# A change to a kernel

A Trainium2 kernel in raw Bass. Each change is traced through the code before it is run; then its result is given, and at the end why.

## The inputs

From the reference program:

~~~python
kernel_name = 'mk_flamingo_gated_d2_seqx_r4_1c288c'
~~~

The reference program's inputs, by name, type and shape:

~~~text
x: float32 [2, 512, 256]
ctx_768: float32 [2, 1024, 192]
mask_BxS2_bk0: bool [2, 1024]
g_xattn: float32 [2]
g_ffn: float32 [2]
L0_xattn_ln_x_g: float32 [192]
L0_xattn_ln_x_b: float32 [192]
L0_xattn_ln_l_g: float32 [256]
L0_xattn_ln_l_b: float32 [256]
L0_xattn_qn_g: float32 [64]
L0_xattn_kn_g: float32 [64]
L0_xattn_Wq: float32 [256, 256]
L0_xattn_Wkv: float32 [512, 192]
L0_xattn_Wlkv: float32 [512, 256]
L0_xattn_Wo: float32 [256, 256]
L0_xattn_bo: float32 [256]
L0_ffn_k0: bool [512, 1024]
L0_ffn_k1: bool [1024, 1024]
L0_ffn_k2: bool [1024, 256]
L0_ffn_s0: float32 []
L0_ffn_s1: float32 []
L0_ffn_s2: float32 []
L1_xattn_Wq: float32 [256, 1024]
L1_xattn_Wk: float32 [192, 1024]
L1_xattn_Wv: float32 [192, 1024]
L1_xattn_Wo: float32 [1024, 256]
L1_xattn_bo: float32 [256]
L1_ffn_gate_w: float32 [16, 256]
L1_ffn_gate_bias: float32 [16]
L1_ffn_w1: float32 [16, 192, 256]
L1_ffn_w2: float32 [16, 256, 192]
L1_ffn_w3: float32 [16, 192, 256]
L1_ffn_ws1: float32 [192, 256]
L1_ffn_ws2: float32 [256, 192]
L1_ffn_ws3: float32 [192, 256]
~~~

## The kernel

This version passes the check below. Parts that the changes do not touch are left out, as marked.

~~~python
from contextlib import ExitStack
import concourse.bass as bass
from concourse import mybir
from concourse.alu_op_type import AluOpType as ALU
F32 = mybir.dt.float32
F32R = mybir.dt.float32r
U8 = mybir.dt.uint8
U32 = mybir.dt.uint32
ACT = mybir.ActivationFunctionType
AX = mybir.AxisListType
P = 128
NB, S, D = 2, 512, 256
KT = D // P
TT = S // P
NCTX, DC = 1024, 192
DC1 = DC - P
CT = NCTX // P
DH = 64
NK0 = NCTX + S
NK1 = NCTX
HG = 4
NG1 = 1024 // DH // HG
UNITS = 16
BLOCKS = UNITS // 2
FF = 1024
MT = FF // P
# ... lines 27 to 29 left out
SCALE = DH ** -0.5
# ... lines 31 to 36 left out
CTX_BANKS = [3, 4, 2, 5]
# ... lines 38 to 44 left out
R_LN, R_W, R_XC = 0, 4096, 10240
R_AT = 2048
R_ATT0 = 14336
R_ATT1 = 18432
R_COLS = 40960
# ... lines 50 to 57 left out
def program(nc, stack, x_d, ctx_d, ctxT_d, mask_d, cst_d, bo_d, gbias_d, w0_d, k0_d, k1_d, k2_d, w1_d,
            gw_d, we_d, eye_d, ones_d, iota_d, out_d, comb_d):
    def sb(name, shape, dt=F32):
        return stack.enter_context(nc.sbuf_tensor(name, shape, dt))
    def sem(name):
        return stack.enter_context(nc.semaphore(name))
    R = sb("R", [P, R_COLS], F32R)
# ... lines 65 to 81 left out
    LNH0 = R[:, R_LN:R_LN + 1024].rearrange("p (k n) -> p k n", k=KT)
    LNL0 = R[:, R_LN + 1024:R_LN + 2048].rearrange("p (k n) -> p k n", k=KT)
    LNH = R[:, R_LN:R_LN + 2048].rearrange("p (k n) -> p k n", k=KT)
    LNL = R[:, R_LN + 2048:R_LN + 4096].rearrange("p (k n) -> p k n", k=KT)
    XC0 = [R[:, R_XC + 2048 * j:R_XC + 2048 * (j + 1)].rearrange("p (k n) -> p k n", k=2) for j in range(2)]
    XC1 = [R[:, R_XC + 4096 * j:R_XC + 4096 * (j + 1)].rearrange("p (k n) -> p k n", k=2) for j in range(2)]
    zero = R[:, 9728:9728 + P]
    pair1_keys = [FA[:, 2560:3072], FA[:, 3584:4096]]
    WH = R[:, R_W:R_W + W0_COLS]
    WL = R[:, R_W + W0_COLS:R_W + 2 * W0_COLS]
    xn = [FA[:, 1536 + D * t:1536 + D * (t + 1)] for t in range(TT)]
    late0 = [FA[:, 2048 + D * t:2048 + D * (t + 1)] for t in range(TT)]
    late1 = [FA[:, 2048:2304], FA[:, 2304:2560], FA[:, 3584:3840], FA[:, 3840:4096]]
    early = [wst[:, 1536:1792], wst[:, 1792:2048], xs[:, 0:256], xs[:, 256:512]]
    latent_aff = [[FA[:, 2560:3072], FA[:, 3072:3584]], [FA[:, 3584:4096], FA[:, 1024:1536]]]
    ctx_v = [buf[:, 0:CT * DC].rearrange("p (t n) -> p t n", t=CT) for buf in (FA, wst)]
    ctx_aff = [[FB[:, 1792 + 512 * kt:2304 + 512 * kt] for kt in range(2)],
               [FA[:, 1536 + 512 * kt:2048 + 512 * kt] for kt in range(2)]]
    PS = stack.enter_context(nc.psum_tensor("PS", [P, 8, 512], F32))
    class Attention:
        def __init__(self, layer):
            self.layer = layer
            nk = NK0 if layer == 0 else NK1
            self.nk, self.kt, self.ng, self.nb = nk, nk // P, nk // 512, nk // 512
            at = R_ATT0 if layer == 0 else R_ATT1
            def take(cols):
                nonlocal at
                at += cols
# ... lines 110 to 116 stand in the diff
                self.at = [[take(1024).rearrange("p (j n) -> p j n", j=2) for _ in range(2)]] * NB
            else:
                self.at = [[R[:, at_b + 1024 * j:at_b + 1024 * (j + 1)].rearrange("p (j n) -> p j n", j=2)
                            for j in range(2)] for at_b in (R_AT, R_XC)]
            self.probs = FA[:, 0:2 * nk].rearrange("p (r n) -> p r n", r=2)
            self.tmp = FA[:, 3072:3584].rearrange("p (r n) -> p r n", r=2)
            self.wo = (W0 if layer == 0 else W1)["wo"]
            self.score = [PS[:, 3 * r:3 * r + self.nb, :].rearrange("p b n -> p (b n)") for r in range(2)]
        def turn(self, u, g_):
            if g_ == 0:
                return PS[:, 6, :]
            return PS[:, 2, :] if self.layer == 1 else PS[:, 3 * (u % 2) + g_, :]
    L0, L1 = Attention(0), Attention(1)
    halves = [(slice(0, DH), slice(DH, P)), (slice(DH, P), slice(0, DH))]
    def key_block(i):
# ... lines 132 to 138 stand in the diff
    mask8 = FB[:, NK0:NK0 + 256].bitcast(U8)
    at32 = FB[:, 1792:2816].rearrange("p (j n) -> p j n", j=2)
    h1 = [R[:, 18432 + 8192 * j:18432 + 8192 * (j + 1)].rearrange("p (k n) -> p k n", k=MT) for j in range(2)]
    fw0 = R[:, 34816:36864].rearrange("p (k n) -> p k n", k=KT)
    fw1 = R[:, 36864:38912].rearrange("p (r k n) -> p r k n", r=2, k=MT)
    fh2 = R[:, 38912:40960].rearrange("p (r j n) -> p r j n", r=2, j=2)
    fw2 = R[:, 9216:9728].rearrange("p (r n) -> p r n", r=2)
    hf = FA[:, 0:1024].rearrange("p (r n) -> p r n", r=2)
    k0b = FA[:, 2560:3584].bitcast(U8).rearrange("p (k n) -> p k n", k=4)
    k12b = FB[:, 2048:2688].bitcast(U8).rearrange("p (r n) -> p r n", r=2)
    ew = [[R[:, R_W + 1536 * r + 768 * j:R_W + 1536 * r + 768 * (j + 1)] for j in range(2)] for r in range(2)]
    eh = R[:, 18432:20480].rearrange("p (r j n) -> p r j n", r=2, j=2)
    gw = [R[:, 9856 + 32 * j:9888 + 32 * j].rearrange("p (k n) -> p k n", k=KT) for j in range(2)]
    est = wst[:, 0:1536].rearrange("p (r n) -> p r n", r=2)
    silu = FA[:, 0:1024].rearrange("p (r n) -> p r n", r=2)
    hcomb = FA[:, 1024:2048].rearrange("p (r n) -> p r n", r=2)
    hful = FA[:, 2560:3584].rearrange("p (r n) -> p r n", r=2)
    comb = FB[:, 0:2048].rearrange("p (r n) -> p r n", r=2)
    gst = wst[:, 1536:1568]
    RT = FB[:, 2048:2816]
    comb_rows = [xs[0:E, :], FA[0:E, 3584:4096]]
    names = (
        "x_in0 x_in1 ctx_in mask_in cst_in bo_in w0_in0 w0_in1 w1_in k0_in k1_in0 k1_in1 ctxT_in0 ctxT_in1 gw_in we_in0 we_in1 comb_in0 comb_in1 "
        "comb_out stores zeroed gates bo_gated bo_added w0_split maskbias_ready "
        "ln_var ln_std ln_xn ln_turned ln_aff ln_hi ln_lo cx_var cx_std cx_xn cx_turned cx_aff cx_hi cx_lo "
        "qk0_done qk0_raw qk0_sq qk0_ss qk0_norm qk0_rr qk0_spread qk0_rb qk0_scaled qk0_hi qk0_lo qk0_lo_pool v0_done v0_hi v0_lo "
        "scored_context scored maxed expd turned p_hi p_lo pv_done o_tmp o_sum rsum rspread rbc at_norm at_hi at_lo wo_done x_att "
# ... lines 166 to 172 stand in the diff
            eng.wait_ge(s[name], value)
    class Steps:
        def __init__(self, eng, name):
            self.eng, self.sem, self.base, self.n = eng, s[name], 0, 0
        def __call__(self, ins):
            self.n += 1
            ins.then_inc(self.sem, 1)
        def wait(self):
            self.eng.wait_ge(self.sem, self.base + self.n)
    mm = nc.tensor.matmul
    eye_ap = eye[:, :]
    def three(pairs):
        out = []
        for (ah, al), (bh, bl) in pairs:
            out += [(ah, bh), (al, bh), (ah, bl)]
        return out
    def group(out, passes, skip=False):
        for n, (a, b) in enumerate(passes):
            last = mm(out, a, b, start=(n == 0), stop=(n == len(passes) - 1), skip_group_check=skip)
        return last
    def wcol(layer, name, kt, width, a, b):
        off = (W0 if layer == 0 else W1)[name] + kt * width
        return off + a, off + b
    def wpair(layer, name, kt, width, a, b, rows=P):
        lo, hi = wcol(layer, name, kt, width, a, b)
        return WH[0:rows, lo:hi], WL[0:rows, lo:hi]
    def context_passes(layer, name, width, a, b, xc, c, z, weights_first):
# ... lines 200 to 206 stand in the diff
    def _(sp):
        sp.sem_inc(s["f3_done"], AHEAD_F3)
        sp.sem_inc(s["e_y"], AHEAD_Y)
        sp.sem_inc(s["g_done"], AHEAD_G)
        sp.dma_start(x[:, 0:TT, :], x_d[0].rearrange("(t p) n -> p t n", p=P)).then_inc(s["x_in0"], 16)
        sp.dma_start(cst[:, 0:NC_], cst_d).then_inc(s["cst_in"], 16)
        sp.dma_start(eye[:, :], eye_d).then_inc(s["cst_in"], 16)
        sp.dma_start(cst[:, 20:36], gbias_d.partition_broadcast(P)).then_inc(s["cst_in"], 16)
        sp.dma_start(cst[:, 36:52], iota_d.partition_broadcast(P)).then_inc(s["cst_in"], 16)
        sp.dma_start(half_ones[:, :], ones_d).then_inc(s["cst_in"], 16)
        sp.dma_start(ctx_v[0], ctx_d[0].rearrange("(t p) n -> p t n", p=P)).then_inc(s["ctx_in"], 16)
        sp.dma_start(wst[:, 0:CHUNK], w0_d[:, 0:CHUNK]).then_inc(s["w0_in0"], 16)
        sp.dma_start(wst[:, CHUNK:2 * CHUNK], w0_d[:, CHUNK:2 * CHUNK]).then_inc(s["w0_in1"], 16)
        sp.dma_start(mask8, mask_d[0:1, :].partition_broadcast(P)).then_inc(s["mask_in"], 16)
        sp.dma_start(x[:, TT:2 * TT, :], x_d[1].rearrange("(t p) n -> p t n", p=P)).then_inc(s["x_in1"], 16)
        sp.dma_start(bo[:, :], bo_d[0:1, :].partition_broadcast(P)).then_inc(s["bo_in"], 16)
        sp.wait_ge(s["w0_split"], 1)
        sp.dma_start(wst[:, 0:CHUNK], w0_d[:, 2 * CHUNK:3 * CHUNK]).then_inc(s["w0_in0"], 16)
        sp.wait_ge(s["w0_split"], 3)
        sp.dma_start(ctx_v[1], ctx_d[1].rearrange("(t p) n -> p t n", p=P)).then_inc(s["ctx_in"], 16)
        sp.wait_ge(s["maskbias_ready"], 1)
        sp.dma_start(mask8, mask_d[1:2, :].partition_broadcast(P)).then_inc(s["mask_in"], 16)
        sp.wait_ge(s["bo_added"], NB)
        sp.dma_start(bo[:, :], bo_d[1:2, :].partition_broadcast(P)).then_inc(s["bo_in"], 16)
        sp.wait_ge(s["turned"], 2 * UNITS * L0.ng)
# ... lines 232 to 237 left out
        def context_load(c):
            kt, h = c // 2, c % 2
            for to in ((0,) if kt == 0 else (0, DC1)):
                rows = P if kt == 0 else DC1
# ... lines 242 to 252 left out
        for m in range(2, MT):
# ... lines 254 to 288 left out
        for t in range(NB * TT):
            sp.wait_ge(s["out_ready"], t + 1)
# ... lines 291 to 293 left out
    def _(pool):
        step = Steps(pool, "pool_step")
        g = nc.gpsimd
        def split(hi, lo, src):
            step(g.tensor_scalar(hi, src, 1.0, 0.0, ALU.mult, ALU.add))
            step.wait()
            return g.tensor_tensor(lo, src, hi.bitcast(F32), ALU.subtract)
        def pair1_low(C, count):
            for n in range(2):
                pool.wait_ge(s["pj_hi"], count + n)
                for h, (rows, other) in enumerate(halves):
                    cols = slice(512 * n, 512 * n + 512)
                    g.tensor_tensor(L1.k[other, 2 + h, cols], pair1_keys[n][rows, :], L1.k[rows, 2 + h, cols].bitcast(F32),
                                    ALU.subtract).then_inc(s["k_lo"], 1)
                    pool.wait_ge(s["k_lo"], 4 * (C - 2) + 2 * n + h + 1)
        def stack_low(c, n):
            return g.tensor_scalar(WH[DC1:P, c:c + n], WL[DC1:P, c:c + n].bitcast(F32), 1.0, 0.0, ALU.mult, ALU.add)
        def copy_queries(L, C, count):
            name = "qk0_hi" if L.layer == 0 else "pj_hi"
            pool.wait_ge(s[name], count)
            for slot in range(HG):
                rows, other = halves[slot % 2]
                pool.sem_inc(s["pool_free"], 1)
                g.tensor_scalar(L.q[other, slot, :], L.q[rows, slot, :].bitcast(F32), 1.0, 0.0, ALU.mult,
# ... lines 318 to 323 stand in the diff
            last = split(WH[:, c * CHUNK:(c + 1) * CHUNK], WL[:, c * CHUNK:(c + 1) * CHUNK], src)
            if c == W0["kv"] // CHUNK + 1:
                step(last)
                step.wait()
                last = stack_low(W0["kv"] + 512, 512)
            last.then_inc(s["w0_split"], 1)
            if c == W0["kv"] // CHUNK + 1:
                pool.wait_ge(s["w0_split"], c + 1)
        for b in range(NB):
            pool.wait_ge(s["ln_xn"], 2 * b + 1)
            pool.wait_ge(s["bo_gated"], 1)
            for t in range(TT):
                last = g.tensor_tensor(x[:, b * TT + t, :], x[:, b * TT + t, :], bo[:, :], ALU.add)
            last.then_inc(s["bo_added"], 1)
            pool.wait_ge(s["cx_hi"], 4 * b + 4)
            pool.wait_ge(s["bo_added"], b + 1)
            g.tensor_scalar(XC0[0][DC1:P, 1, :], XC0[0][0:DC1, 1, :].bitcast(F32), 1.0, 0.0, ALU.mult,
# ... lines 341 to 346 stand in the diff
                pool.wait_ge(s["qk0_lo_pool"], 8 * b + i + 1)
        pool.wait_ge(s["at_lo"], 4)
        pool.wait_ge(s["wo_done"], 4)
        g.memset(zero.bitcast(F32), 0.0).then_inc(s["zeroed"], 1)
        for m in range(MT):
            pool.wait_ge(s[f"k1_in{m % 2}"], 32 * (m // 2 + 1))
            if m >= 2:
                pool.wait_ge(s["f3_done"], AHEAD_F3 + 2 * m - 2)
            step(g.tensor_scalar(fw1[:, m % 2].rearrange("p k n -> p (k n)"), k12b[:, m % 2, 0:FF], 2.0, -1.0, ALU.mult, ALU.add))
            step.wait()
            g.tensor_scalar(fw2[:, m % 2], k12b[:, m % 2, FF:FF + D], 2.0, -1.0, ALU.mult, ALU.add).then_inc(s["fw1_ready"], 1)
            if m == 1:
                for c in range(4):
                    kt, h = c // 2, c % 2
                    pool.wait_ge(s[f"ctxT_in{h}"], 16 if kt == 0 else 48)
                    cols = slice(1024 * h, 1024 * h + 1024)
                    split(XC1[0][:, kt, cols], XC1[1][:, kt, cols], FB[:, cols]).then_inc(s["xc_lo"], 1)
                pool.wait_ge(s["w1_in"], 16)
                n = W1["wo"]
                step(split(WH[:, 0:n], WL[:, 0:n], wst[:, 0:n]))
                step.wait()
                stack_low(W1["k"] + 256, 256)
                stack_low(W1["v"] + 256, 256).then_inc(s["w1q_split"], 1)
                pool.wait_ge(s["w1q_split"], 1)
                split(WH[:, n:W1_COLS], WL[:, n:W1_COLS], wst[:, n:W1_COLS]).then_inc(s["w1o_split"], 1)
        for b in range(NB):
            pool.wait_ge(s["ln_xn"], 2 * NB + NB + b + 1)
            pool.wait_ge(s["bo_gated"], 2)
# ... lines 375 to 381 stand in the diff
            copy_queries(L1, 2 * i + 1, 28 * i - 14 + 2)
            pair1_low(2 * i + 1, 28 * i - 14 + 5)
            pool.wait_ge(s["w1_in"], 16 * i + 16)
            pool.wait_ge(s["pj_done"], 28 * i)
            n = W1["wo"]
            pool.sem_inc(s["pool_free"], 1)
            g.tensor_scalar(WH[:, 0:n], wst[:, 0:n], 1.0, 0.0, ALU.mult, ALU.add).then_inc(s["pool_step"], 1)
            pool.wait_ge(s["pool_step"], step.n + 3 * (i - 1) + 1)
            g.tensor_tensor(WL[:, 0:n], wst[:, 0:n], WH[:, 0:n].bitcast(F32), ALU.subtract).then_inc(s["pool_step"], 1)
            pool.wait_ge(s["pool_step"], step.n + 3 * (i - 1) + 2)
            pool.sem_inc(s["pool_free"], 1)
            stack_low(W1["k"] + 256, 256)
            stack_low(W1["v"] + 256, 256).then_inc(s["w1q_split"], 1)
            pool.wait_ge(s["w1q_split"], i + 1)
            copy_queries(L1, 2 * i + 2, 28 * i + 2)
            pair1_low(2 * i + 2, 28 * i + 5)
            pool.wait_ge(s["wo_done"], 4 + 4 * i)
            pool.sem_inc(s["pool_free"], 1)
            g.tensor_scalar(WH[:, n:W1_COLS], wst[:, n:W1_COLS], 1.0, 0.0, ALU.mult, ALU.add).then_inc(s["pool_step"], 1)
            pool.wait_ge(s["pool_step"], step.n + 3 * (i - 1) + 3)
            g.tensor_tensor(WL[:, n:W1_COLS], wst[:, n:W1_COLS], WH[:, n:W1_COLS].bitcast(F32),
                            ALU.subtract).then_inc(s["w1o_split"], 1)
            pool.wait_ge(s["w1o_split"], i + 1)
        step.n += 3 * (NG1 - 1)
        copy_queries(L1, 2 * NG1 + 1, 28 * NG1 - 14 + 2)
# ... lines 407 to 409 left out
        split(gw[0].rearrange("p k n -> p (k n)"), gw[1].rearrange("p k n -> p (k n)"), gst).then_inc(s["gw_split"], 1)
# ... lines 411 to 413 left out
        with pool.Fori(0, ET // 2) as i:
            for r in range(2):
                pool.wait_ge(s[f"we_in{r}"], 16 * i + 16)
                if r == 1:
                    pool.wait_ge(s["wo_done"], 4 + 4 * NG1)
                pool.wait_ge(s["g_done"], AHEAD_G + 4 * i + 2 * r - 2)
                pool.sem_inc(s["pool_free"], 1)
                g.tensor_scalar(ew[r][0][:, 0:512], est[:, r, 0:512], 1.0, 0.0, ALU.mult, ALU.add).then_inc(s["pool_step"], 1)
                pool.wait_ge(s["pool_step"], base + 4 * i + 2 * r + 1)
                g.tensor_tensor(ew[r][1][:, 0:512], est[:, r, 0:512], ew[r][0][:, 0:512].bitcast(F32),
                                ALU.subtract).then_inc(s["e_split_in"], 1)
                pool.wait_ge(s["e_y"], AHEAD_Y + 4 * i + 2 * r - 2)
                pool.sem_inc(s["pool_free"], 1)
                g.tensor_scalar(ew[r][0][:, 512:768], est[:, r, 512:768], 1.0, 0.0, ALU.mult, ALU.add).then_inc(s["pool_step"], 1)
                pool.wait_ge(s["pool_step"], base + 4 * i + 2 * r + 2)
                g.tensor_tensor(ew[r][1][:, 512:768], est[:, r, 512:768], ew[r][0][:, 512:768].bitcast(F32),
                                ALU.subtract).then_inc(s["e_split_out"], 1)
    @block.tensor
    def _(pe):
        def ln_turn(n, banks, tokens=xn):
            pe.wait_ge(s["ln_xn"], n)
            for kt in range(KT):
                for t in range(TT):
                    last = nc.tensor.transpose(PS[:, banks[kt], t * P:t * P + P], tokens[t][:, kt * P:kt * P + P], eye_ap)
            last.then_inc(s["ln_turned"], 1)
        def scores(L, C, u, n):
# ... lines 440 to 446 stand in the diff
                pe.wait_ge(s["p_lo"], G0 + L.ng * (u - 2) + n + 1)
# ... lines 448 to 454 stand in the diff
                last.then_inc(s["scored_context"], 1)
        def attention(L, b, C, filler=None):
            U0, K0 = UNITS * C, BLOCKS * C
            G0 = L.ng * UNITS * C if L.layer == 0 else 32 * C + 32
            def turn(u, g_):
                G = G0 + L.ng * u + g_
                if g_ == 0:
                    pe.wait_ge(s["expd"], U0 + u + 1)
                if L.layer == 1 or g_ == 0:
                    first(pe, "p_lo", G - L.ng + 1)
                out = L.turn(u, g_)
                for i in range(4):
                    c = (4 * g_ + i) * P
                    last = nc.tensor.transpose(out[:, i * P:i * P + P], L.probs[:, u % 2, c:c + P], eye_ap)
                last.then_inc(s["turned"], 1)
            def values(k, half):
                hd = 2 * (k // 4) + k % 2
                if half == 0:
                    pe.wait_ge(s["p_lo"], G0 + L.ng * (2 * k + 2))
                    first(pe, "o_sum", K0 + k)
                n = L.kt // 2
                for kt in range(half * n, half * n + n):
                    for j in range(2):
                        last = mm(PS[:, 7, 0:256], L.v[:, kt, hd, :], L.pt[j][:, k % 2, kt, :],
                                  start=(kt == 0 and j == 0), stop=(kt == L.kt - 1 and j == 1))
                if half == 1:
                    last.then_inc(s["pv_done"], 1)
            if L.layer == 0:
                pe.wait_ge(s["q_twice"], HG * C + HG)
# ... lines 484 to 489 stand in the diff
                    for n in range(L.nb):
                        scores(L, C, u, n)
            first(pe, "x_att", 2 * C - 1)
            for u in range(UNITS + 2):
                if u < UNITS:
                    for g_ in range(L.ng):
                        turn(u, g_)
                if L.layer == 0 and u + 2 == UNITS // 2:
                    pe.wait_ge(s["qk0_lo"], 8 * b + 8)
                    pe.wait_ge(s["qk0_lo_pool"], 8 * b + 8)
                if L.layer == 1 and u + 2 == UNITS // 2:
                    pe.wait_ge(s["k_lo"], 4 * (C - 1))
                if u + 2 < UNITS:
                    scores(L, C, u + 2, 0)
                    if L.layer == 1:
                        scores(L, C, u + 2, 1)
                elif filler:
                    filler(u)
                if u == 2:
                    first(pe, "x_att", 2 * C)
                    if L.layer == 1:
                        pe.wait_ge(s["ln_lo"], 4 * NB + 4)
                if u >= 2:
                    values(u // 2 - 1, u % 2)
                if u + 2 < UNITS and L.layer == 0:
# ... lines 515 to 523 left out
        def out_project(L, b, C):
            pe.wait_ge(s["at_lo"], 2 * C + 2)
            for w in range(2):
                for e in range(2):
                    tt = 2 * w + e
                    pairs = [(tuple(L.at[b][j][:, p, tt * P:tt * P + P] for j in range(2)),
                              (WH[:, L.wo + p * D:L.wo + p * D + D], WL[:, L.wo + p * D:L.wo + p * D + D]))
                             for p in range(2)]
                    last = group(PS[:, 6 + w, e * D:e * D + D], three(pairs))
                last.then_inc(s["wo_done"], 1)
        pe.wait_ge(s["cst_in"], 80)
        def context_turn(b, gg):
            pe.wait_ge(s["cx_xn"], b + 1)
            for kt in range(2):
                rows = P if kt == 0 else DC1
                for t in range(4):
                    last = nc.tensor.transpose(PS[0:rows, CTX_BANKS[2 * gg + kt], t * P:t * P + P],
                                               ctx_v[b][:, 4 * gg + t, kt * P:kt * P + rows], eye_ap)
                last.then_inc(s["cx_turned"], 1)
        ln_turn(2, LN_BANKS[0])
        context_turn(0, 0)
        context_turn(0, 1)
        for b in range(NB):
            pe.wait_ge(s["ln_lo"], 2 * b + 2)
# ... lines 548 to 553 stand in the diff
                    last = mm(PS[:, 4, i * 8 + tt * 2:i * 8 + tt * 2 + 2],
                              FB[:, 1792 + 512 * (i % 2) + tt * P:1792 + 512 * (i % 2) + tt * P + P],
                              half_ones[:, :], start=True, stop=True)
                last.then_inc(s["qk0_ss"], 1)
            lat = [(LNH0[:, kt, :], LNL0[:, kt, :]) for kt in range(KT)]
            for i in range(8):
                if i >= 4:
                    pe.wait_ge(s["qk0_sq"], 8 * b + i - 3)
                if i < 2:
                    passes = three([(wpair(0, "q", kt, 256, i * P, i * P + P), lat[kt]) for kt in range(KT)])
                else:
                    p, n = (i - 2) // 3, (i - 2) % 3
                    if n < 2:
                        passes = context_passes(0, "kv", 512, p * P, p * P + P, XC0, n * 512, n * 512 + 512, True)
                    else:
                        passes = three([(wpair(0, "lkv", kt, 512, p * P, p * P + P), lat[kt]) for kt in range(KT)])
                group(PS[:, i % 4, :], passes).then_inc(s["qk0_done"], 1)
                if i >= 1:
                    square_sums(i - 1)
            square_sums(7)
            def value_tile(t):
                if t >= 3:
                    pe.wait_ge(s["v0_lo"], 12 * b + t - 2)
                if t < CT:
                    passes = context_passes(0, "kv", 512, 256, 512, XC0, t * P, t * P + P, False)
# ... lines 579 to 595 left out
            def next_norm(u):
                if u == UNITS:
                    pe.wait_ge(s["p_lo"], L0.ng * (UNITS * b + UNITS - 1))
                    ln_turn(2 * NB + b, LN_BANKS[0], early)
            attention(L0, b, b, next_norm)
            pe.wait_ge(s["p_lo"], L0.ng * UNITS * (b + 1))
# ... lines 602 to 607 left out
            out_project(L0, b, b)
        pe.wait_ge(s["fw0_ready"], KT)
        for j in range(2 * MT):
            h, m = j // MT, j % MT
# ... lines 612 to 624 left out
        pe.wait_ge(s["f_lo"], 2 * MT)
        def ffn2(j, m, r, h):
            if h == 0:
                pe.wait_ge(s["fw1_ready"], m + 1)
            pe.wait_ge(s["f_act"], 2 * MT + j - 3)
            passes = [(fw1[:, r, kt, :], X[:, kt, h * 512:h * 512 + 512]) for kt in range(MT) for X in h1]
            group(PS[:, (2 * r + h) % 4, :], passes).then_inc(s["f2_done"], 1)
        def ffn3(j, r, h):
            pe.wait_ge(s["f_lo"], 2 * MT + j + 1)
# ... lines 634 to 640 left out
        with pe.Fori(0, MT // 2 - 1) as i:
# ... lines 642 to 644 left out
        base = 2 * MT - 4
        for c in range(4):
            if c < 3:
                ffn2(base + c + 1, MT - 2 + (c + 1) // 2, (c + 1) // 2, (c + 1) % 2)
# ... lines 649 to 674 left out
        def heads(g_, more):
            for b in range(NB):
# ... lines 677 to 686 left out
                attention(L1, b, C, next_projections if nxt else None)
# ... lines 688 to 696 left out
                    pe.wait_ge(s["at_norm"], 2 * C + 2)
                    project(1 - b, J1, range(8, 14))
                else:
                    pe.wait_ge(s["gw_split"], 1)
                    router(0)
                if b == 0:
                    pe.wait_ge(s["w1o_split"], g_ + 1)
                out_project(L1, b, C)
                if nxt:
                    first_scores(C + 1, J1, 1)
        def first_scores(C, J1, u):
            if u == 0:
                pe.wait_ge(s["q_twice"], HG * C + HG)
            pe.wait_ge(s["pj_lo"], J1 + (14 if u else 6))
            for n in range(L1.nb):
                scores(L1, C, u, n)
        pe.wait_ge(s["w1q_split"], 1)
        pe.wait_ge(s["xc_lo"], 4)
        pe.wait_ge(s["f_act"], 4 * MT)
        project(0, 0, range(12), FIRST_ORDER, FIRST_BANKS)
        pe.wait_ge(s["pj_lo"], 10)
        ln_turn(3 * NB + 1, LN_BANKS[0])
        pe.wait_ge(s["ln_lo"], 4 * NB + 2)
# ... lines 720 to 725 stand in the diff
        with pe.Fori(0, NG1 - 1) as g_:
            heads(g_, True)
        heads(NG1 - 1, False)
        def zero_banks(w):
            return mm(PS[:, w, :], zero, LNH[:, 0, 0:512], start=True, stop=False, skip_group_check=True)
        def gate_up(j, tile, r, h):
            if h == 0:
                pe.wait_ge(s["e_split_in"], tile + 1)
            first(pe, "e_full", j - 1)
            for part in (1, 0):
                c = part * 256
                pairs = [((ew[r][0][:, c + kt * P:c + kt * P + P], ew[r][1][:, c + kt * P:c + kt * P + P]),
                          (LNH[:, kt, h * 512:h * 512 + 512], LNL[:, kt, h * 512:h * 512 + 512]))
                         for kt in range(KT)]
                group(PS[:, 2 * h + part, :], three(pairs)).then_inc(s["g_done" if part == 0 else "u_done"], 1)
        def down(j, tile, r, h):
            if h == 0:
                pe.wait_ge(s["e_split_out"], tile + 1)
            pe.wait_ge(s["e_lo"], j + 1)
            for tt in range(TT):
                T = TT * h + tt
                for a, w in three([((eh[:, h, 0, tt * P:tt * P + P], eh[:, h, 1, tt * P:tt * P + P]),
                                    (ew[r][0][:, 512:768], ew[r][1][:, 512:768]))]):
# ... lines 749 to 786 left out
    def _(act):
        a_ = nc.scalar.activation
        col = {n: cst[:, i:i + 1] for i, n in enumerate(CONST)}
        def ln_root(n, cols=TT):
            act.wait_ge(s["ln_var"], n)
            a_(rstd[:, 8:8 + cols], rstd[:, 0:cols], ACT.Sqrt).then_inc(s["ln_std"], 1)
# ... lines 793 to 796 left out
        def exp(L, C, u):
            U0 = UNITS * C
            G0 = L.ng * UNITS * C if L.layer == 0 else 32 * C + 32
# ... lines 800 to 806 left out
        def attention(L, b, C, filler=None):
            U0, K0 = UNITS * C, BLOCKS * C
            G0 = L.ng * UNITS * C if L.layer == 0 else 32 * C + 32
            def out_copy(k):
# ... lines 811 to 813 left out
                a_(L.tmp[DH * h:DH * h + DH, k % 2, :], PS[0:DH, 7, 0:256], ACT.Copy).then_inc(s["o_tmp"], 1)
            if L.layer == 0:
# ... lines 816 to 846 left out
        def context(b, i):
            gg, kt = i // 2, i % 2
            rows = P if kt == 0 else DC1
            act.wait_ge(s["cx_turned"], 4 * b + i + 1)
            first(act, "cx_lo", 4 * b + i - 1)
            src = PS[0:rows, CTX_BANKS[i], :]
            gain = dict(bias=col[f"ln_x_b{kt}"][0:rows], scale=col[f"ln_x_g{kt}"][0:rows])
            a_(ctx_aff[b][kt][0:rows, :], src, ACT.Identity, **gain).then_inc(s["cx_aff"], 1)
            a_(XC0[0][0:rows, kt, gg * 512:gg * 512 + 512], src, ACT.Identity, **gain).then_inc(s["cx_hi"], 1)
# ... lines 856 to 861 left out
        for b in range(NB):
# ... lines 863 to 876 left out
            def value_hi(t):
                act.wait_ge(s["v0_done"], 12 * b + t + 1)
                a_(L0.v[:, t, :, 0:DH], PS[:, 5 + t % 3, 0:256].rearrange("p (h c) -> p h c", h=HG),
# ... lines 880 to 882 left out
            for i in range(8):
                value_hi(3 + i)
                act.wait_ge(s["qk0_scaled"], 8 * b + i + 1)
                p, cols = key_block(i)
                for h, (rows, other) in enumerate(halves):
                    last = a_((L0.q if i < 2 else L0.k)[rows, 2 * p + h, cols], FA[rows, 512 * i:512 * i + 512], ACT.Copy)
# ... lines 889 to 898 left out
            attention(L0, b, b, next_norm)
            out_hi(L0, b, b)
# ... lines 901 to 903 left out
        for j in range(2 * MT):
# ... lines 905 to 912 left out
        with act.Fori(0, MT // 2) as i:
            for c in range(4):
                act.wait_ge(s["f2_done"], 4 * i + c + 1)
                act.wait_ge(s["f_lo"], 2 * MT + 4 * i + c - 1)
                a_(hf[:, c % 2, :], PS[:, c, :], ACT.Relu, scale=tg[:, 5:6]).then_inc(s["f_act"], 1)
        def project_hi(C, J0, jobs, order=range(14), banks=PROJ_BANKS):
            for n in jobs:
                j = order[n]
                act.wait_ge(s["pj_done"], J0 + n + 1)
                src = PS[:, banks[n], :]
                if j < 6:
                    for h, (rows, other) in enumerate(halves):
                        if j < 2:
                            ins = a_(L1.q[rows, 2 * j + h, :], src[rows, :], ACT.Copy, scale=SCALE)
                        else:
                            p, c = (j - 2) // 2, (j - 2) % 2 * 512
                            ins = a_(L1.k[rows, 2 * p + h, c:c + 512], src[rows, :], ACT.Copy)
                else:
                    ins = a_(L1.v[:, j - 6, :, 0:DH], src[:, 0:256].rearrange("p (h c) -> p h c", h=HG), ACT.Copy)
                if j in (4, 5):
                    first(act, "k_lo", 4 * (C - 2))
                    ins = a_(pair1_keys[j - 4], src, ACT.Copy)
                ins.then_inc(s["pj_hi"], 1)
        def heads(g_, more):
            for b in range(NB):
# ... lines 938 to 945 left out
                attention(L1, b, C, next_projections if nxt else next_norm)
                if nxt:
                    project_hi(C + 1, J1, range(4, 10))
                    exp(L1, C + 1, 0)
                else:
                    ln_split(3 * NB + 1, 0, LNH)
                out_hi(L1, b, C)
# ... lines 953 to 960 left out
        exp(L1, NB, 0)
# ... lines 962 to 982 left out
    def _(dve):
        step = Steps(dve, "dve_step")
        v = nc.vector
        def inc(ins, name):
            ins.then_inc(s[name], 1)
        def statistics(src, tiles, means, var, inv):
            for t in range(tiles):
                last = v.bn_stats(st6[:, t, :], src(t))
# ... lines 991 to 999 left out
        def norm_statistics(src):
            inc(statistics(src, TT, mv, rstd[:, 4:8], rstd[:, 0:TT]), "ln_var")
        def norm_apply(n, src, dst=xn):
            dve.wait_ge(s["ln_std"], n)
            for t in range(TT):
                last = v.tensor_scalar(dst[t], src(t), mv[:, t, 0:1], rstd[:, 8 + t:9 + t], ALU.subtract, ALU.mult)
            inc(last, "ln_xn")
        def norm(n, src, dst=xn):
            norm_statistics(src)
            norm_apply(n, src, dst)
# ... lines 1010 to 1020 left out
        def split_norm(n, b, banks=None):
            for kt in range(KT):
                dve.wait_ge(s["ln_hi"], 2 * (n - 1) + kt + 1)
                cols = slice(b * S, b * S + S)
                inc(v.tensor_tensor(LNL[:, kt, cols], PS[:, (banks or LN_BANKS[b])[kt], :], LNH[:, kt, cols].bitcast(F32), ALU.subtract), "ln_lo")
        def maximum(L, C, u):
            U0 = UNITS * C
            r = u % 2
            if L.layer == 0:
# ... lines 1030 to 1042 left out
        def attention(L, b, C, filler=None):
            U0, K0 = UNITS * C, BLOCKS * C
            G0 = L.ng * UNITS * C if L.layer == 0 else 32 * C + 32
            def split(u):
                for g_ in range(L.ng):
                    dve.wait_ge(s["p_hi"], G0 + L.ng * u + g_ + 1)
                    hi, lo = (L.pt[j][:, (u // 2) % 2, 4 * g_:4 * g_ + 4, (u % 2) * P:(u % 2) * P + P] for j in range(2))
                    turned = L.turn(u, g_).rearrange("p (t n) -> p t n", t=4)
                    inc(v.tensor_tensor(lo, turned, hi.bitcast(F32), ALU.subtract), "p_lo")
            def out_sum(k):
# ... lines 1053 to 1056 left out
                rows = slice(DH * h, DH * h + DH)
                inc(v.tensor_tensor(at32[rows, p, qh * 256:qh * 256 + 256], PS[DH:P, 7, 0:256], L.tmp[rows, k % 2, :],
                                    ALU.add), "o_sum")
            def spread_sums():
# ... lines 1061 to 1064 left out
                for p in range(2):
                    for qh in range(2):
                        src = rr[:, 8 * p + 4 * qh:8 * p + 4 * qh + 4].rearrange("p (h q) -> p q h", h=2)
                        dst = FA[:, 512 * p + 256 * qh:512 * p + 256 * qh + 256].rearrange("p (q h c) -> p q h c", q=2, h=2)
                        last = v.tensor_copy(dst, src.unsqueeze(3).to_broadcast([P, 2, 2, DH]))
                    inc(last, "rspread")
            if L.layer == 0:
                maximum(L, C, 0)
            for u in range(UNITS + 3):
# ... lines 1074 to 1077 left out
                if u < UNITS:
                    split(u)
# ... lines 1080 to 1092 left out
        def out_add(L, b, C):
            first(dve, "x_att", 2 * C)
            for w in range(2):
                dve.wait_ge(s["wo_done"], 2 * C + w + 1)
                xt = x[:, b * TT + 2 * w:b * TT + 2 * w + 2, :].rearrange("p t n -> p (t n)")
                inc(v.scalar_tensor_tensor(xt, PS[:, 6 + w, :], tg[:, L.layer:L.layer + 1], xt, ALU.mult, ALU.add), "x_att")
# ... lines 1099 to 1105 left out
        step(v.tensor_scalar(tg[:, 7:8], cst[:, q_:q_ + 1], SCALE, None, ALU.mult))
# ... lines 1107 to 1111 left out
        def context_lo(b, i):
            gg, kt = i // 2, i % 2
            rows = P if kt == 0 else DC1
            cols = slice(gg * 512, gg * 512 + 512)
            dve.wait_ge(s["cx_hi"], 4 * b + i + 1)
            inc(v.tensor_tensor(XC0[1][0:rows, kt, cols], ctx_aff[b][kt][0:rows, :],
                                XC0[0][0:rows, kt, cols].bitcast(F32), ALU.subtract), "cx_lo")
# ... lines 1119 to 1134 left out
        for b in range(NB):
# ... lines 1136 to 1154 left out
            def value_lo(t):
                dve.wait_ge(s["v0_hi"], 12 * b + t + 1)
                inc(v.tensor_tensor(L0.v[:, t, :, DH:P], PS[:, 5 + t % 3, 0:256].rearrange("p (h c) -> p h c", h=HG),
                                    L0.v[:, t, :, 0:DH].bitcast(F32), ALU.subtract), "v0_lo")
            def spread(i):
# ... lines 1160 to 1162 left out
                inc(v.tensor_copy(FB[:, c:c + 512].rearrange("p (n c) -> p n c", c=DH),
                                  rr[:, 8 * i:8 * i + 8].unsqueeze(2).to_broadcast([P, 8, DH])), "qk0_spread")
# ... lines 1165 to 1189 left out
            attention(L0, b, b, next_norm)
            out_norm(L0, b)
            out_lo(L0, b, b)
# ... lines 1193 to 1200 left out
            out_add(L0, b, b)
        dve.wait_ge(s["x_att"], 4)
        norm(2 * NB + 2, x_tiles(1))
        def ffn_split(j, r, hi, lo):
# ... lines 1205 to 1207 left out
            inc(v.tensor_tensor(lo, hf[:, r, :], hi.bitcast(F32), ALU.subtract), "f_lo")
        for j in range(2 * MT):
            h, m = j // MT, j % MT
            if j == 6:
                split_norm(NB + 2, 1)
            ffn_split(j, j % 2, h1[0][:, m, h * 512:h * 512 + 512], h1[1][:, m, h * 512:h * 512 + 512])
        with dve.Fori(0, MT // 2) as i:
            for c in range(4):
                dve.wait_ge(s["f3_done"], AHEAD_F3 + 4 * i + c - 1)
                ffn_split(2 * MT + 4 * i + c, c % 2, fh2[:, c % 2, 0, :], fh2[:, c % 2, 1, :])
        def x_update(gate, name, banks=range(4)):
            for w in banks:
                xt = x[:, 2 * w:2 * w + 2, :].rearrange("p t n -> p (t n)")
                last = v.scalar_tensor_tensor(xt, PS[:, 4 + w, :], tg[:, gate:gate + 1], xt, ALU.mult, ALU.add)
                if name == "out_ready":
                    last.then_inc(s[name], 2)
            return last
        def project_lo(J0, jobs, order=range(14), banks=PROJ_BANKS):
            for n in jobs:
                j = order[n]
                dve.wait_ge(s["pj_hi"], J0 + n + 1)
                if j in (4, 5):
                    dve.wait_ge(s["pj_lo"], J0 + n)
                    dve.sem_inc(s["pj_lo"], 1)
                    continue
                src = PS[:, banks[n], :]
# ... lines 1234 to 1240 stand in the diff
                            ins = v.tensor_tensor(L1.k[other, 2 * p + h, cols], src[rows, :],
                                                  L1.k[rows, 2 * p + h, cols].bitcast(F32), ALU.subtract)
                else:
                    ins = v.tensor_tensor(L1.v[:, j - 6, :, DH:P], src[:, 0:256].rearrange("p (h c) -> p h c", h=HG),
                                          L1.v[:, j - 6, :, 0:DH].bitcast(F32), ALU.subtract)
                inc(ins, "pj_lo")
        def heads(g_, more):
            for b in range(NB):
                C = 2 * g_ + b + 2
                nxt = b == 0 or more
                J1 = 28 * g_ + 14 * (b + 1)
                def next_projections(u):
                    project_lo(J1, {UNITS: range(2), UNITS + 1: range(2, 4)}.get(u, ()))
                def next_norm(u):
                    if u == 1:
                        dve.wait_ge(s["x_att"], 2 * C)
                        norm_statistics(x_tiles(0))
                    elif u == 4:
                        dve.wait_ge(s["k_lo"], 4 * (C - 1))
                        norm_apply(4 * NB + 1, x_tiles(0), late0)
                attention(L1, b, C, next_projections if nxt else next_norm)
                if not nxt:
                    split_norm(3 * NB + 1, 0)
                if nxt:
                    project_lo(J1, range(4, 6))
                out_norm(L1, C)
                if nxt:
                    project_lo(J1, range(6, 8))
                    maximum(L1, C + 1, 0)
                    project_lo(J1, range(8, 10))
                out_lo(L1, b, C)
                if nxt:
                    project_lo(J1, range(10, 14))
                out_add(L1, b, C)
        dve.wait_ge(s["bo_in"], 32)
        inc(v.tensor_scalar(bo[:, :], bo[:, :], tg[:, 1:2], None, ALU.mult), "bo_gated")
        def ffn_out(b):
            dve.wait_ge(s["f3_done"], AHEAD_F3 + 2 * MT - 1 + b)
# ... lines 1279 to 1292 left out
        maximum(L1, NB, 0)
# ... lines 1294 to 1324 left out
        def do(ins):
            step(ins)
# ... lines 1327 to 1393 left out
        for b in range(NB):
            dve.wait_ge(s["e_y"], AHEAD_Y + 2 * ET - 1 + b)
            x_update(3, "out_ready", range(2 * b, 2 * b + 2))
def kernel(**inputs):
# ... lines 1398 to 1401 left out
    def pack(*parts):
        out = []
        for w in parts:
            rows, cols = w.shape
            tiles = -(-rows // 128)
            full = np.zeros((tiles * 128, cols), w.dtype)
# ... lines 1408 to 1410 left out
            out.append(full.reshape(tiles, 128, cols).transpose(1, 0, 2).reshape(128, tiles * cols))
        return np.concatenate(out, axis=1)
    w0 = pack(a["L0_xattn_Wq"].T, a["L0_xattn_Wlkv"].T, a["L0_xattn_Wkv"].T, a["L0_xattn_Wo"].T)
    w1 = np.stack([pack(*[a[f"L1_xattn_{n}"][:, 256 * g:256 * g + 256] for n in ("Wq", "Wk", "Wv")],
# ... lines 1415 to 1422 left out
    k1 = np.stack([pack(a["L0_ffn_k1"][:, 128 * m:128 * m + 128]) for m in range(MT)])
    k2 = a["L0_ffn_k2"].reshape(MT, 128, D)
# ... lines 1425 to 1438 left out
    half_ones[:DH, 0] = half_ones[DH:, 1] = 1 / DH
    arrays = {
# ... lines 1441 to 1444 left out
        "w1": w1, "gw": pack(a["L1_ffn_gate_w"].T), "we": we, "eye": np.eye(128, dtype=np.float32),
# ... lines 1446 to 1455 left out
~~~

## The check

Each version is built for the chip and then run in the instruction-level simulator with its race detector on. The run must end, and the outputs must be finite and agree with the reference within bounds. A version can fail by a data race, a semaphore race, a deadlock, NaN or inf, wrong values, a read of memory that it has not written, or a refusal by the build. The simulator fills memory that was never written with NaN and refuses most reads of bytes that still belong to an earlier tile.

## Change 1, to the kernel above

~~~diff
--- before.py
+++ after.py
@@ -110,7 +110,7 @@
                 return R[:, at - cols:at]
             self.q = take(HG * 512).rearrange("p (j n) -> p j n", j=HG)
             self.k = take(HG * nk).rearrange("p (j n) -> p j n", j=HG)
-            self.q_lo = (take(1024) if layer == 1 else R[:, R_AT:R_AT + 1024]).rearrange("p (j n) -> p j n", j=2)
+            self.q_lo = (take(HG * 512) if layer == 1 else R[:, R_AT:R_AT + HG * 512]).rearrange("p (j n) -> p j n", j=HG)
             self.v = take(self.kt * 512).rearrange("p (t h c) -> p t h c", h=HG, c=P)
             self.pt = [take(2 * self.kt * 256).rearrange("p (r t n) -> p r t n", r=2, t=self.kt) for _ in range(2)]
             if layer == 1:
@@ -132,7 +132,7 @@
         return (i, slice(0, 512)) if i < 2 else ((i - 2) // 3, slice((i - 2) % 3 * 512, (i - 2) % 3 * 512 + 512))
     def key_low(eng, i, h):
         (rows, other), (p, cols) = halves[h], key_block(i)
-        lo = L0.q_lo[rows, p, cols] if i < 2 else L0.k[other, 2 * p + h, cols]
+        lo = L0.q_lo[rows, 2 * p + h, cols] if i < 2 else L0.k[other, 2 * p + h, cols]
         hi = (L0.q if i < 2 else L0.k)[rows, 2 * p + h, cols]
         return eng.tensor_tensor(lo, FA[rows, 512 * i:512 * i + 512], hi.bitcast(F32), ALU.subtract)
     maskbias = FB[:, 0:NCTX]
@@ -166,7 +166,7 @@
         "q_twice k_lo cx_twice pj_done pj_hi pj_lo w1q_split w1o_split xc_lo "
         "fw0_ready fw1_ready f1_done f2_done f_act f_hi f_lo f3_done x_ffn "
         "ones_set gw_split gate_done gate_sig rt_comb rt_turned rt_copied e_split_in e_split_out g_done u_done e_comb e_silu e_full e_hi e_lo e_y "
-        "out_ready dve_step pool_step pool_free").split()
+        "out_ready qlo_zeroed xc_zeroed dve_step pool_step pool_free").split()
     s = {n: sem(n) for n in names}
     def first(eng, name, value):
         if not isinstance(value, int) or value > 0:
@@ -200,7 +200,7 @@
         w0, w1 = wpair(layer, name, 0, width, a, b), wpair(layer, name, 1, width, a, b)
         x0 = tuple(xc[j][:, 0, c:z] for j in range(2))
         pairs = [(w0[0], x0[0]), (w0[1], x0[0]), (w0[0], x0[1]),
-                 (w1[0], xc[0][:, 1, c:z]), (w1[0][0:DC1], xc[1][0:DC1, 1, c:z])]
+                 (w1[0], xc[0][:, 1, c:z]), (w1[0], xc[1][:, 1, c:z])]
         return pairs if weights_first else [(x_, w) for w, x_ in pairs]
     block = stack.enter_context(nc.Block())
     @block.sync
@@ -318,6 +318,14 @@
                                 ALU.add).then_inc(s["q_twice"], 1)
                 pool.wait_ge(s["q_twice"], HG * C + slot + 1)
             pool.sem_inc(s["pool_free"], 1)
+        def zero_spare_queries(L, count):
+            for h, (rows, other) in enumerate(halves):
+                spare = L.q_lo.rearrange("p (a h) n -> p h a n", h=2)[other, h]
+                g.memset(spare.bitcast(F32), 0.0).then_inc(s["qlo_zeroed"], 1)
+                pool.wait_ge(s["qlo_zeroed"], count + h + 1)
+        g.memset(XC0[1][DC1:P, 1, :].bitcast(F32), 0.0).then_inc(s["xc_zeroed"], 1)
+        pool.wait_ge(s["xc_zeroed"], 1)
+        zero_spare_queries(L0, 0)
         for c in range(W0_COLS // CHUNK):
             pool.wait_ge(s[f"w0_in{c % 2}"], 16 * (c // 2 + 1))
             src = wst[:, (c % 2) * CHUNK:(c % 2) * CHUNK + CHUNK]
@@ -341,6 +349,8 @@
                             ALU.add).then_inc(s["cx_twice"], 1)
             pool.wait_ge(s["cx_twice"], b + 1)
             copy_queries(L0, b, 8 * b + 2)
+            if b == 1:
+                zero_spare_queries(L0, 2)
             for i in range(8):
                 pool.wait_ge(s["qk0_hi"], 8 * b + i + 1)
                 key_low(g, i, 1).then_inc(s["qk0_lo_pool"], 1)
@@ -375,7 +385,9 @@
             for t in range(TT):
                 last = g.tensor_tensor(x[:, b * TT + t, :], x[:, b * TT + t, :], bo[:, :], ALU.add)
             last.then_inc(s["bo_added"], 1)
+        pool.wait_ge(s["f2_done"], 2 * MT)
         pool.wait_ge(s["bo_added"], 2 * NB)
+        zero_spare_queries(L1, 4)
         copy_queries(L1, 2, 14)
         pair1_low(2, 5)
         with pool.Fori(1, NG1) as i:
@@ -440,7 +452,6 @@
             U0 = UNITS * C
             G0 = L.ng * UNITS * C if L.layer == 0 else 32 * C + 32
             p, h, qt = u // 8, (u // 2) % 2, ((u // 4) % 2) * 2 + u % 2
-            rows = slice(DH * h, DH * h + DH)
             if n == 0:
                 first(pe, "expd", U0 + u - 1)
             elif L.layer == 0 and u >= 2:
@@ -448,7 +459,7 @@
             tok, keys = slice(qt * P, qt * P + P), slice(n * 512, n * 512 + 512)
             last = group(L.score[u % 2][:, keys],
                          [(L.q[:, 2 * p + h, tok], L.k[:, 2 * p + h, keys]),
-                          (L.q_lo[rows, p, tok], L.k[rows, 2 * p + h, keys])])
+                          (L.q_lo[:, 2 * p + h, tok], L.k[:, 2 * p + h, keys])])
             if n == L.nb - 1:
                 last.then_inc(s["scored"], 1)
             elif n == 1:
@@ -484,6 +495,7 @@
                 pe.wait_ge(s["qk0_lo"], 8 * b + 5)
                 pe.wait_ge(s["qk0_lo_pool"], 8 * b + 5)
                 pe.wait_ge(s["qk0_scaled"], 8 * b + 8)
+                pe.wait_ge(s["qlo_zeroed"], 2 * b + 2)
                 for u in (0, 1):
                     if u == 1:
                         pe.wait_ge(s["v0_lo"], 12 * b + 12)
@@ -548,6 +560,7 @@
             pe.wait_ge(s["cx_lo"], 4 * b + 4)
             pe.wait_ge(s["cx_twice"], b + 1)
             pe.wait_ge(s["w0_split"], 3)
+            pe.wait_ge(s["xc_zeroed"], 1)
             def square_sums(i):
                 pe.wait_ge(s["qk0_sq"], 8 * b + i + 1)
                 for tt in range(TT):
@@ -720,6 +733,7 @@
         project(0, 0, range(12, 14), FIRST_ORDER, FIRST_BANKS)
         pe.wait_ge(s["x_ffn"], NB)
         pe.wait_ge(s["pj_lo"], 14)
+        pe.wait_ge(s["qlo_zeroed"], 6)
         first_scores(NB, 0, 0)
         first_scores(NB, 0, 1)
         ln_turn(3 * NB + 2, SPARE_BANKS)
@@ -1234,7 +1248,7 @@
                 if j < 6:
                     for h, (rows, other) in enumerate(halves):
                         if j < 2:
-                            ins = v.scalar_tensor_tensor(L1.q_lo[rows, j, :], src[rows, :], SCALE,
+                            ins = v.scalar_tensor_tensor(L1.q_lo[rows, 2 * j + h, :], src[rows, :], SCALE,
                                                          L1.q[rows, 2 * j + h, :].bitcast(F32), ALU.mult, ALU.subtract)
                         else:
                             p, cols = (j - 2) // 2, slice((j - 2) % 2 * 512, (j - 2) % 2 * 512 + 512)
~~~

### Trace

1. The hunks in order.
- `q_lo` grows from 1024 to `HG * 512` = 2048 columns with 4 slots. Layer 0 uses `R[:, 2048:4096]`, layer 1 uses `take(2048)`.
- `key_low` writes slot `2 * p + h` of `L0.q_lo`.
- New semaphores `qlo_zeroed` and `xc_zeroed`.
- `context_passes`: the fifth pass reads all 128 rows of `w1[0]` and `xc[1][:, 1, c:z]`, for both XC0 and XC1.
- Pool: new `zero_spare_queries`, a memset of `XC0[1][DC1:P, 1, :]`, and `zero_spare_queries(L0, 0)`.
- Pool: `zero_spare_queries(L0, 2)` at b = 1.
- Pool: a wait `f2_done >= 16`, then `zero_spare_queries(L1, 4)`.
- `scores`: `rows` removed, and the second pass uses 128 rows.
- PE: waits `qlo_zeroed >= 2b+2`, `xc_zeroed >= 1`, `qlo_zeroed >= 6`.
- DVE `project_lo` writes slot `2 * j + h` of `L1.q_lo`.

2. Layout of R. Layer 0 takes start at 14336: q 14336..16384, k 16384..22528, v 22528..28672, pt 28672..40960. These are unchanged, since its `q_lo` is not taken.
Layer 1 starts at 18432: q 18432..20480, k 20480..24576, q_lo 24576..26624, v (8·512) 26624..30720, pt 30720..34816 and 34816..38912, at 38912..39936 and 39936..40960.
The end equals `R_COLS` = 40960, so everything is in bounds. v, pt and at each move up by 1024.

3. Do the moved layer-1 buffers meet live FFN data? `h1` is 18432..34816, `fw0` 34816..36864, `fw1` 36864..38912, `fh2` 38912..40960.
- v stays inside `h1`. Its writes follow `pj_done`, which follows the `ffn2` matmuls on PE, and matmuls complete in program order.
- pt[1] now reaches 38912, covering all of `fw1`, whose readers are the same `ffn2` matmuls. `fw1` was already covered by the old pt[1] and at.
- at now covers all of `fh2`. It is written after `pv_done`, later than every `ffn3` on PE, and those `ffn3` waited `f_lo` for the `fh2` writes.
- `eh` at 18432..20480 is untouched.

4. Shape and partitions of the spare view. `"p (a h) n -> p h a n"` indexed `[other, h]` gives slots h and 2+h on the 64 partitions of `other`, starting at 64 for h=0 and 0 for h=1. `key_low` and `project_lo` write `rows` of slot 2p+h. Slot 0 gets rows 0..63 data and rows 64..127 zero; slot 1 gets the reverse. Every byte of the four slots has a writer. A GpSimd memset to SBUF is legal, and `g.memset(zero.bitcast(F32), 0.0)` has the same form on R.

5. Score arithmetic. `k[rows]` holds hi and `k[other]` holds lo. `q` is duplicated over both halves. The new pass gives q_lo·k_hi + 0·k_lo. `k[other]` is already read by the first pass under `qk0_lo`, `qk0_lo_pool`, `k_lo` and `pj_lo`, so it is finite and ordered. The sum is unchanged.

6. `qlo_zeroed` counts. Call (L0,0) reaches 1, 2; call (L0,2) reaches 3, 4; call (L1,4) reaches 5, 6. Pool waits for each value before its next increment. PE waits for 2, 4 and 6, each met by one increment only. No memset depends on a PE step that lies behind these waits: at b=1 the memset needs `qk0_hi >= 10`, produced before `attention(L0, 1)`. `f2_done` totals 2·MT = 16 by ACT's wait `4 * i + c + 1` at i=3, c=3, so the pool wait is reachable. The `ffn2` inputs `fw1_ready` come earlier on pool.

7. First zeroing of `L0.q_lo` at 2048..4096. `LNH0` is 0..1024 and `LNL0` 1024..2048, so they are clear. Other users are `L0.at[0]` (2048..3072, 3072..4096) and `LNL`. `at[0]` is written after attention b=0, whose scores waited `qlo_zeroed >= 2` and finished before `pv_done`. That overwrites the zeros, which explains the second zeroing.

8. Does the second zeroing race with `out_project(L0, 0, 0)` reading `at[0]`? The memset follows `copy_queries(L0, 1, 10)`, which waits `qk0_hi >= 10`. That follows `qk0_scaled`, and so `qk0_done` for b=1, matmuls issued after `out_project` for b=0. The Trainium skill, page "PSUM — Partial Sum Buffer", states that matmuls start and complete in program order, so the reads are finished. The `key_low` writes into 3072..4096 wait `qk0_hi` as well. On pool, `key_low(g, i, 1)` writes partitions 64..127 of slots 1 and 3 while the memsets there touch 0..63, and the waits on `qlo_zeroed` sit between them.

9. Do `LNL` writes (2048..4096) hit the grown `q_lo` during attention b=1? `LNL[:, kt, cols]` for token half 0 is 2048..2560 and 3072..3584. `split_norm` waits `ln_hi`, which follows `ln_turn(2 * NB + b, ...)` at `u == UNITS`, after the last scores issued at u=13. The second range is new but ordered by the same chain. The call sites are left out. `at[1]` lies at `R_XC`, and `at[0]` is consumed by then.

10. XC0 fifth pass. `XC0[1][64:128, 1, :]` is R 13312..14336, zeroed once. Other writers over the two batches: `context_lo` writes rows 0..63 only for kt=1, and pool copies into `XC0[0]` (11264..12288). `L0.at[1]` is 10240..12288, which misses 13312, and it is written after b=1's context passes. The zeros therefore last for both batches, and `xc_zeroed >= 1` orders the read. `WH[64:128]` holds the stacked low weights, already read by the fourth pass.

11. XC1 fifth pass. It now reads `XC1[1][64:128, 1, :]`, R 16384..18432, with no memset. The writer is `split(XC1[0][:, kt, cols], XC1[1][:, kt, cols], FB[:, cols])` on all 128 rows, ordered by `xc_lo >= 4`. For kt=1, `context_load` loops `to in (0, DC1)` with 64 rows, so the 64 features are loaded twice and rows 64..127 are written. These rows hold x_lo again, and `stack_low` put w_lo in `WH[DC1:P]`. The pass becomes w_hi·x_lo + w_lo·x_lo. The extra term is the lo·lo product, part of the exact product and second order in the rounding residue. Values stay finite and move toward the exact result. The DMA body lines are left out.

12. Layer-1 zeroing at 24576..26624, inside `h1[0]` (kt 6 and 7). Readers are `ffn2`, closed by `pool.wait_ge(s["f2_done"], 2 * MT)`, and the `f_lo` subtract of `ffn_split`, which PE waits for before `ffn2`. The `h1` writes precede through `f_lo`. DVE writes the complementary partitions of the same columns, so bytes are disjoint. No other layer-1 buffer overlaps, so the zeros hold through all head groups, and PE reads only after `qlo_zeroed >= 6`. The zeroing precedes `copy_queries(L1, 2, 14)`, adding no cycle.

13. Weighing. No overflow, unwritten read or unmet wait appears in the printed lines. The riskiest new access is the layer-1 memset over live `h1`, closed by `pool.wait_ge(s["f2_done"], 2 * MT)`. Next is the b=1 memset over `at[0]`, closed by the `qk0_hi >= 10` wait. A residual race through omitted lines is possible but not shown. The version is expected to pass.

Verdict before the run: it passes the check (chance of passing: 80 in 100).

### Result

The version passed the check. It also gave the right result on a Trainium2 chip.

## Why change 1 passed

A near version failed with a data race:

~~~text
RaceCondition: Serialization hazard (Pool instruction with Q7 core 4 writing SBUF partitions 64-79 then Pool instruction with Q7 core 0 writing SBUF partitions 64-79): the earlier instruction is Pool instruction #90 and engine Pool is only synchronized with Pool instructions through #82 when the current instruction issues; two Q7 cores both reading, or both writing, the same 16 SBUF partitions at the same time can corrupt data and hang the Pool engine (seen on trn2 hardware). Make the Pool engine wait for the earlier instruction's completion before it issues the current one.
Earlier instruction:
[cut]
~~~

From that version to this one:

~~~diff
--- before.py
+++ after.py
@@ -387,6 +387,6 @@
             last.then_inc(s["bo_added"], 1)
         pool.wait_ge(s["f2_done"], 2 * MT)
+        pool.wait_ge(s["bo_added"], 2 * NB)
         zero_spare_queries(L1, 4)
-        pool.wait_ge(s["bo_added"], 2 * NB)
         copy_queries(L1, 2, 14)
         pair1_low(2, 5)
~~~

The tight place is on Pool, where `zero_spare_queries(L1, 4)` follows the loop `g.tensor_tensor(x[...], x[...], bo[:, :], ALU.add)`. The loop's last add increments `bo_added`. The function's first memset (h = 0) covers `other = slice(DH, P)`, partitions 64..127, so it starts at 64, while the adds start at partition 0.

The deciding rule comes from the message: two Q7 cores must not write the same 16 SBUF partitions at the same time. It speaks of partitions, not bytes, and `x` and `L1.q_lo` are different tensors. The Trainium skill, page "GPSIMD Engine Reference", states that consecutive Pool instructions are no barrier between cores. On trn2 this has been seen to corrupt data and hang the engine, as the message says; this near version was not run on a chip.

In the near version only `pool.wait_ge(s["f2_done"], 2 * MT)` stood before the memset, and that is a TensorE count. Between the two places of the `bo_added` wait stands only `zero_spare_queries(L1, 4)`, and only its first memset starts at partition 64, so that memset is the core-0 instruction. Instruction #90 (core 4), which that wait covers, fits the last of the eight adds. #82 then fits the last `fw2` write of the loop over `m`, directly before the adds; `f2_done` covers it because `ffn2` waits for `fw1_ready`.

Here `pool.wait_ge(s["bo_added"], 2 * NB)` stands before the memset, so Pool has seen the adds complete. The original kernel had the same wait ahead of `copy_queries(L1, 2, 14)`, which also writes partitions 64..127.

The trace in hindsight. The trace forecast the pass without examining the line that the near version broke. Step 12 closed the layer-1 memset by bytes only, citing the `f2_done` wait, and never looked at the Pool adds before it. Step 13 ranked the `h1` overlap riskiest and omitted `pool.wait_ge(s["bo_added"], 2 * NB)`.

Step 3 holds where it says "`fw1` was already covered by the old pt[1] and at". The old pt[1] ended at 37888 and the old at spanned 37888..39936, so together they covered `fw1` at 36864..38912; the layout numbers recount correctly.

Steps 9 and 11 rested on left-out lines (`split_norm` call sites, `context_load` body). The pass and the chip result settle those doubts and step 13's residual race.

To carry over. When a GpSimd write starting at partition 64 is added after GpSimd writes over all 128 partitions, check that a wait by Pool or an explicit drain before it covers the earlier instruction's completion, even when the tensors share no bytes. A wait on another engine's semaphore does not supply that unless that engine has waited for the instruction, directly or through other engines' waits.
